# A change to a kernel

A Trainium2 kernel in raw Bass. Each change is traced through the code before it is run; then its result is given, and at the end why.

## The inputs

From the reference program:

~~~python
kernel_name = 'mk_gnn_ffn_d2_gnn_r8_4e0767'
~~~

The reference program's inputs, by name, type and shape:

~~~text
x: float32 [1250, 512]
src: int32 [20000]
dst: int32 [20000]
edge_attr_4: float32 [20000, 4]
edge_attr_8: float32 [20000, 8]
edge_weight: float32 [20000]
L0_gnn_weight: float32 [512, 512]
L0_gnn_bias: float32 [512]
L0_ffn_ln1_g: float32 [512]
L0_ffn_ln1_b: float32 [512]
L0_ffn_wq: float32 [512, 512]
L0_ffn_wk: float32 [512, 512]
L0_ffn_wv: float32 [512, 512]
L0_ffn_wo: float32 [512, 512]
L0_ffn_ln2_g: float32 [512]
L0_ffn_ln2_b: float32 [512]
L0_ffn_wr: float32 [512, 64]
L0_ffn_w1: float32 [64, 512, 256]
L0_ffn_b1: float32 [64, 256]
L0_ffn_w2: float32 [64, 256, 512]
L0_ffn_b2: float32 [64, 512]
L1_gnn_W_up0: float32 [128, 128]
L1_gnn_W_up1: float32 [128, 128]
L1_gnn_W_mlp1: float32 [8, 64]
L1_gnn_W_mlp2: float32 [64, 64]
L1_gnn_W_mlp3: float32 [64, 64]
L1_gnn_W_mlp4: float32 [64, 512]
L1_gnn_W_out0: float32 [256, 128]
L1_gnn_W_out1: float32 [256, 128]
L1_ffn_router_w1: float32 [128, 512]
L1_ffn_router_b1: float32 [128]
L1_ffn_router_w2: float32 [8, 128]
L1_ffn_router_b2: float32 [8]
L1_ffn_norm_s_w: float32 [512]
L1_ffn_norm_s_b: float32 [512]
L1_ffn_norm_t_w: float32 [512]
L1_ffn_norm_t_b: float32 [512]
L1_ffn_sp_in_w: float32 [4, 1536, 512]
L1_ffn_sp_in_b: float32 [4, 1536]
L1_ffn_sp_out_w: float32 [4, 512, 512]
L1_ffn_sp_out_b: float32 [4, 512]
L1_ffn_tq_w: float32 [4, 512, 512]
L1_ffn_tq_b: float32 [4, 512]
L1_ffn_tk_w: float32 [4, 512, 512]
L1_ffn_tk_b: float32 [4, 512]
L1_ffn_tv_w: float32 [4, 512, 512]
L1_ffn_tv_b: float32 [4, 512]
L1_ffn_tp_w: float32 [4, 512, 512]
L1_ffn_tp_b: float32 [4, 512]
L1_ffn_cross_in_w: float32 [1536, 512]
L1_ffn_cross_in_b: float32 [1536]
L1_ffn_cross_out_w: float32 [512, 512]
L1_ffn_cross_out_b: float32 [512]
L1_ffn_norm_mlp_w: float32 [512]
L1_ffn_norm_mlp_b: float32 [512]
L1_ffn_mlp_w1: float32 [2048, 512]
L1_ffn_mlp_b1: float32 [2048]
L1_ffn_mlp_w2: float32 [512, 2048]
L1_ffn_mlp_b2: float32 [512]
~~~

## The kernel

This version passes the check below. Parts that the changes do not touch are left out, as marked.

~~~python
from contextlib import ExitStack, contextmanager
import numpy as np
import concourse.bass as bass
from concourse import mybir
F32 = mybir.dt.float32
BF16 = mybir.dt.bfloat16
I32 = mybir.dt.int32
U32 = mybir.dt.uint32
ALU = mybir.AluOpType
ACT = mybir.ActivationFunctionType
AX = mybir.AxisListType.X
N = 1250
D = 512
TN = 125
NT = N // TN
DC = D // 128
# ... lines 17 to 31 stand in the diff
HD = D // HEADS
EXPERTS = 64
CAP = 2 * (N * 2 // EXPERTS)
CAPW = 96
FF = 256
MLP = 4 * D
EPS = 1e-5
SILU_GAIN = 1.679177
COLS = [slice(0, 512), slice(512, 1024), slice(1024, N)]
PCOL = {}
# ... lines 42 to 51 left out
def stage(nc, *names):
    sems = [nc.alloc_semaphore(f"{n}_{nc.next_id()}") for n in names]
    with nc.Block() as block:
        yield (block, *sems)
    nc.clear_and_free_semaphores(sems)
    nc.all_engine_barrier()
class Chain:
    def __init__(self, eng, sem):
        self.eng, self.sem, self.n = eng, sem, 0
    def mark(self, ins):
        self.n += 1
        ins.then_inc(self.sem, 1)
    def step(self, ins):
        self.mark(ins)
        self.eng.wait_ge(self.sem, self.n)
    def join(self):
        self.eng.wait_ge(self.sem, self.n)
def tiles_of(dram):
    return dram.rearrange("(i p) d -> p i d", p=TN)
def make_constants(nc, c):
    with stage(nc, "made", "loaded") as (block, made, loaded):
        @block.sync
        def _(sp):
            sp.dma_start(c.pcol[:, :], c.pcol_d).then_inc(loaded, 16)
            sp.wait_ge(loaded, 16)
        @block.gpsimd
        def _(pool):
            own = Chain(pool, made)
            pool.memset(c.ident[:, :], 0.0).then_inc(made, 1)
# ... lines 81 to 83 left out
            pool.memset(c.mean_col[:, :], 1.0 / N).then_inc(made, 1)
            pool.iota(c.iota_i[:, :], [[1, 256]], base=0, channel_multiplier=0).then_inc(made, 1)
            pool.iota(c.node_i[:, :], [[TN, NT]], base=0, channel_multiplier=1).then_inc(made, 1)
            own.n = 7
            own.join()
            own.mark(pool.affine_select(out=c.ident[:, :], in_=c.ident[:, :], compare_op=ALU.not_equal,
                                        fill=1.0, base=0, pattern=[[-1, 128]], channel_multiplier=1))
            own.mark(pool.affine_select(out=c.lower[:, :], in_=c.lower[:, :], compare_op=ALU.is_gt,
                                        fill=0.0, base=0, pattern=[[1, 128]], channel_multiplier=-1))
            own.mark(pool.affine_select(out=c.causal[:, :], in_=c.causal[:, :], compare_op=ALU.is_ge,
                                        fill=-3.0e38, base=0, pattern=[[-1, 2 * TN]], channel_multiplier=1))
# ... lines 95 to 102 stand in the diff
        ready = x is not None
        x = x if ready else sb("ln_x", [TN, NT, D])
        y = sb("ln_y", [TN, NT, D])
        z = sb("ln_z", [TN, NT, D]) if double else y
        stats = sb("ln_stats", [TN, NT, 6])
        mv = sb("ln_mv", [TN, NT, 2])
# ... lines 109 to 121 stand in the diff
                n = 0
                if not ready:
                    for s, h in zip((loaded, loaded2), halves):
                        sp.dma_start(x[:, h, :], tiles_of(src)[:, h, :]).then_inc(s, 16)
                elif src is not None:
                    sp.dma_start(tiles_of(src), x[:, :, :]).then_inc(stored, 16)
                    n += 16
                if first_out is not None:
                    sp.wait_ge(normed, NT)
                    sp.dma_start(tiles_of(first_out), y[:, :, :]).then_inc(stored, 16)
                    n += 16
                if last_out is not None:
                    sp.wait_ge(normed, NT * len(passes))
                    sp.dma_start(tiles_of(last_out), z[:, :, :]).then_inc(stored, 16)
                    n += 16
                if n:
                    sp.wait_ge(stored, n)
            @block.vector
            def _(dve):
                own = Chain(dve, own_s)
                for k, (a, b) in enumerate(passes):
                    for i in range(NT):
                        if k == 0 and not ready:
                            dve.wait_ge(loaded if i < NT // 2 else loaded2, 16)
# ... lines 146 to 168 left out
            def _(act):
                for k in range(len(passes)):
                    act.wait_ge(var, k + 1)
                    act.activation(root[:, :], root[:, :], ACT.Sqrt).then_inc(rooted, 1)
                if targets:
                    d, g, b = targets[0]
                    for i in range(NT):
                        act.wait_ge(turned, i + 1)
# ... lines 177 to 183 left out
                        ins.then_inc(copied, 1)
            @block.tensor
            def _(pe):
                if targets:
                    for i in range(NT):
                        pe.wait_ge(normed, NT * (len(passes) - 1) + i + 1)
                        if i >= 4:
                            pe.wait_ge(copied, i - 3)
                            if len(targets) > 1:
                                pe.wait_ge(copied2, i - 3)
# ... lines 194 to 265 stand in the diff
    OC = MLP // 128
    CH = [(g, o) for g in range(len(groups)) for o in range(OC)]
    first = lambda g: groups[g][0] * TN
    pieces = [[(0, 500), (500, 750)], [(0, 500)]]
    GN = len(groups[0]) * TN
    with ExitStack() as ctx:
        sb = lambda name, shape, dt=F32: ctx.enter_context(nc.sbuf_tensor(f"{name}_{nc.next_id()}", shape, dt))
# ... lines 273 to 279 left out
        res = sb("ml_res", [TN, NT, D])
# ... lines 281 to 283 left out
        py = ctx.enter_context(nc.psum_tensor(f"ml_py_{nc.next_id()}", [128, 6, 512], F32))
        with stage(nc, "w_in0", "w_in1", "parts_in", "with_part", "with_bias", "s_high", "s_low", "w_high", "w_low",
# ... lines 286 to 288 left out
            w_in = (w_in0, w_in1)
# ... lines 290 to 313 left out
            def _(pool):
                pool.wait_ge(parts_in, 48)
                for i in range(NT):
                    pool.tensor_tensor(res[:, i, :], res[:, i, :], part[:, i, :], ALU.add).then_inc(with_part, 1)
                    pool.wait_ge(with_part, i + 1)
                    pool.tensor_tensor(res[:, i, :], res[:, i, :], b2[:, :], ALU.add).then_inc(with_bias, 1)
                    pool.wait_ge(with_bias, i + 1)
            @block.tensor
            def _(pe):
                pe.wait_ge(s_high, DC)
                pe.wait_ge(s_low, DC)
                for n in range(len(CH) + 1):
                    if n < len(CH):
# ... lines 327 to 331 left out
                        for m, (a, b) in enumerate(pieces[g]):
                            terms = [(w, x, k) for w, x in ((w1_hi, s_hi), (w1_hi, s_lo), (w1_lo, s_hi)) for k in range(DC)]
# ... lines 334 to 337 left out
                    if n >= 1:
# ... lines 339 to 344 left out
                        for i in range(len(groups[g])):
                            terms = ((h_hi, w2_hi), (h_hi, w2_lo), (h_lo, w2_hi))
# ... lines 347 to 405 left out
def attention(nc, c, q_src, kv_src, out_t, wq_d, wk_d, wv_d, bq_d, bk_d, scratch, causal=False, pick=None, send=None,
              save=None, early=None, after=None):
    biased = bq_d is not None
    F32R = mybir.dt.float32r
    PAIRS_ = HEADS // 2
# ... lines 411 to 414 left out
        sb = new(ctx)
# ... lines 416 to 420 left out
        sb = new(main)
# ... lines 422 to 425 left out
        bias = sb("at_bias", [128, 2, PAIRS_])
# ... lines 427 to 434 left out
        rows = lambda t, n: t.rearrange("p (k n) -> p k n", k=n)
# ... lines 436 to 472 left out
        w_d = {"k": wk_d, "v": wv_d, "q": wq_d}
# ... lines 474 to 799 left out
    w_high, w_low, o_high, o_low, bias_in = sems
# ... lines 801 to 830 left out
def out_tokens(nc, c, o_t, w, y, residual_d, bv_d=None, bias_d=None):
    F32R = mybir.dt.float32r
    with ExitStack() as ctx:
        sb = lambda name, shape, dt=F32: ctx.enter_context(nc.sbuf_tensor(f"{name}_{nc.next_id()}", shape, dt))
        w_hi, w_lo = (sb(f"ot_w{n}", [128, DC, D], F32R) for n in range(2))
        o_hi, o_lo = (sb(f"ot_o{n}", [128, DC, N], F32R) for n in range(2))
        res = y
        bias = sb("ot_bias", [TN, D]) if bias_d is not None else None
        bv = sb("ot_bv", [128, DC]) if bv_d is not None else None
        ps = ctx.enter_context(nc.psum_tensor(f"ot_ps_{nc.next_id()}", [128, 8, 512], F32))
        with stage(nc, "bv_in", "bias_in", "res_in", "res_in2", "w_high", "w_low", "o_high", "o_low", "with_bias", "summed",
# ... lines 842 to 845 left out
            def _(sp):
                if bv is not None:
                    sp.dma_start(bv[:, :], bv_d(None)).then_inc(bv_in, 16)
                if bias is not None:
                    sp.dma_start(bias[:, :], bias_d.to_broadcast((TN, D))).then_inc(bias_in, 16)
                sp.dma_start(res[:, 0:4, :], tiles_of(residual_d)[:, 0:4, :]).then_inc(res_in, 16)
                sp.dma_start(res[:, 4:NT, :], tiles_of(residual_d)[:, 4:NT, :]).then_inc(res_in2, 16)
            if bias is not None:
                @block.gpsimd
                def _(pool):
                    pool.wait_ge(bias_in, 16)
                    for i in range(NT):
                        pool.wait_ge(res_in if i < 4 else res_in2, 16)
                        pool.tensor_tensor(res[:, i, :], res[:, i, :], bias[:, :], ALU.add).then_inc(with_bias, 1)
                    pool.wait_ge(with_bias, NT)
            @block.scalar
            def _(act):
                high(act)
            @block.tensor
            def _(pe):
                for i in range(NT):
# ... lines 867 to 869 left out
                    terms = [(a, b, k) for a, b in ((o_hi, w_hi), (o_lo, w_hi), (o_hi, w_lo)) for k in range(DC)]
# ... lines 871 to 894 left out
def out_features(nc, c, o_t, w, bv_d, bias_d, pick, residual_d=None):
    F32R = mybir.dt.float32r
    with ExitStack() as ctx:
        sb = lambda name, shape, dt=F32: ctx.enter_context(nc.sbuf_tensor(f"{name}_{nc.next_id()}", shape, dt))
        w_hi, w_lo = (sb(f"of_w{n}", [128, DC, D], F32R) for n in range(2))
        o_hi, o_lo = (sb(f"of_o{n}", [128, DC, N], F32R) for n in range(2))
        res = sb("of_res", [128, DC, N]) if residual_d is not None else None
        bias = sb("of_bias", [128, DC])
        bv = sb("of_bv", [128, DC])
        ps = ctx.enter_context(nc.psum_tensor(f"of_ps_{nc.next_id()}", [128, 8, 512], F32))
        with stage(nc, "bv_in", "bias_in", "res_in0", "res_in1", "res_in2", "w_high", "w_low", "o_high", "o_low", "summed",
# ... lines 906 to 908 left out
            res_in = (res_in0, res_in1, res_in2)
            items = [(n, o) for n in range(len(CHUNKS)) for o in range(DC)]
            @block.sync
            def _(sp):
                e = sp.value_load(pick, min_val=0, max_val=3)
                sp.dma_start(bv[:, :], bv_d(e)).then_inc(bv_in, 16)
                sp.dma_start(bias[:, :], bias_d(e)).then_inc(bias_in, 16)
                if res is not None:
                    for n, (a, b) in enumerate(CHUNKS):
                        sp.dma_start(res[:, :, a:b], residual_d[:, :, a:b]).then_inc(res_in[n], 16)
                sp.wait_ge(bias_in, 16)
            @block.scalar
            def _(act):
                high(act)
            @block.tensor
            def _(pe):
                for x, (n, o) in enumerate(items):
# ... lines 926 to 928 left out
                    terms = [(a, b, k) for a, b in ((o_hi, w_hi), (o_lo, w_hi), (o_hi, w_lo)) for k in range(DC)]
# ... lines 930 to 936 left out
                    ins.then_inc(summed, 1)
            @block.vector
            def _(dve):
# ... lines 940 to 942 left out
                dve.wait_ge(bias_in, 16)
                for x, (n, o) in enumerate(items):
# ... lines 945 to 947 left out
                    dve.wait_ge(summed, x + 1)
                    cur = ps[:, x % 8, 0:cb - ca]
                    if res is None:
                        ins = dve.tensor_scalar(o_t[:, o, ca:cb], cur, bias[:, o:o + 1], None, ALU.add)
                    else:
                        if o == 0:
                            dve.wait_ge(res_in[n], 16)
# ... lines 955 to 967 stand in the diff
        rows_i = rows[:, :, :].bitcast(I32)
        other = sb("so_other", [TN, EC], I32)
        w = sb("so_w", [TN, EC])
        a4 = sb("so_a4", [TN, EC * 4])
        a8 = sb("so_a8", [TN, EC * 8])
        zero = sb("so_zero", [128, ns * ROW])
# ... lines 974 to 985 left out
        slot = sb("so_slot", [TN, EC])
        part_i = sb("so_parti", [TN, EC], I32)
        tile_i = sb("so_tilei", [TN, EC], I32)
        many = ns * TE // unit
        base = sb("so_base", [128, many])
        ps = ctx.enter_context(nc.psum_tensor(f"so_ps_{nc.next_id()}", [128, 8, 512], F32))
# ... lines 992 to 999 stand in the diff
                sp.dma_start(other[:, :], other_d.rearrange("(p t) -> p t", p=TN)).then_inc(loaded, 16)
                sp.dma_start(w[:, :], w_d.rearrange("(p t) -> p t", p=TN)).then_inc(loaded, 16)
                sp.dma_start(a4[:, :], row3(a4_d)).then_inc(loaded, 16)
# ... lines 1003 to 1008 stand in the diff
                pe.wait_ge(hot, NT)
                for n, j, m in banks:
                    pe.matmul(ps[:, n, 0:m * EC], c.ones[0:TN, :], oh[:, j:j + m, :].rearrange("p a b -> p (a b)"),
                              start=True, stop=True).then_inc(counted, 1)
# ... lines 1013 to 1018 stand in the diff
                own = Chain(dve, own_s)
                dve.wait_ge(loaded, 80)
                own.mark(dve.tensor_copy(rows_i[:, :, 0], other[:, :]))
                own.mark(dve.tensor_copy(rows[:, :, 2], w[:, :]))
                own.mark(dve.memset(rows[:, :, 3], 0.0))
                own.mark(dve.tensor_copy(rows[:, :, 4:8], a4[:, :].rearrange("p (t c) -> p t c", c=4)))
# ... lines 1025 to 1032 left out
                for j in range(NT):
                    dve.tensor_scalar(oh[:, j, :], bucket[:, :], float(j), None, ALU.is_equal).then_inc(hot, 1)
                for n, j, m in banks:
                    dve.wait_ge(counted, n + 1)
# ... lines 1037 to 1058 left out
                dve.wait_ge(counted, 8)
# ... lines 1060 to 1066 left out
                own.join()
                own.step(dve.tensor_reduce(slot[:, :], val[:, :, :].rearrange("p j t -> p t j"), AX, ALU.add))
                own.step(dve.tensor_copy(slot_i[:, :], slot[:, :]))
                own.mark(dve.tensor_scalar(part_i[:, :], slot_i[:, :], TE - 1, None, ALU.bitwise_and))
                own.mark(dve.tensor_scalar(tile_i[:, :], slot_i[:, :], TE.bit_length() - 1, None, ALU.arith_shift_right))
                own.join()
# ... lines 1073 to 1147 stand in the diff
        wr = sb("rt_w", [128, DC, EXPERTS])
        b2 = sb("rt_b2", [EXPERTS, D])
        logit = sb("rt_logit", [TN, NT, EXPERTS])
        probs = sb("rt_probs", [TN, NT, EXPERTS])
        small = sb("rt_small", [TN, 4, NT])
# ... lines 1153 to 1155 left out
        hot = sb("rt_hot", [TN, 2, NT, EXPERTS], BF16)
        both = sb("rt_both", [TN, NT, EXPERTS], BF16)
        before = sb("rt_before", [TN, NT, EXPERTS])
        mine = sb("rt_mine", [TN, NT, EXPERTS])
        pos = sb("rt_pos", [TN, 2, NT])
        keep = sb("rt_keep", [TN, 2, NT])
        place = sb("rt_place", [TN, 2, NT, CAP])
# ... lines 1163 to 1166 left out
        ps = ctx.enter_context(nc.psum_tensor(f"rt_ps_{nc.next_id()}", [128, 8, 512], F32))
        turn_bank = (0, 1, 5)
        with stage(nc, "loaded", "own", "logits", "shifted", "exps", "hot_ready", "ranked", "named_ready", "tokens",
# ... lines 1170 to 1173 left out
            def _(sp):
                sp.dma_start(wr[:, :, :], wr_d).then_inc(loaded, 16)
                sp.dma_start(b2[:, :], b2_d).then_inc(loaded, 16)
                sp.dma_start(part[:, :, :], tiles_of(part_d)).then_inc(part_in, 16)
                prefetch(sp, fetched)
            @block.gpsimd
            def _(pool):
                pool.wait_ge(part_in, 16)
                for i in range(NT):
                    pool.tensor_tensor(acc[:, i, :], acc[:, i, :], part[:, i, :], ALU.add).then_inc(both_in, 1)
                    pool.wait_ge(both_in, i + 1)
            @block.tensor
            def _(pe):
# ... lines 1187 to 1193 left out
                for i in range(NT):
                    dst = ps[0:TN, 2 + i // 8, EXPERTS * (i % 8):EXPERTS * (i % 8) + EXPERTS]
# ... lines 1196 to 1215 left out
            def _(act):
                act.wait_ge(shifted, 1)
                act.activation(probs[:, :, :], logit[:, :, :], ACT.Exp).then_inc(exps, 1)
                for n in range(-(-NT // 4)):
                    m = min(4, NT - 4 * n)
                    act.wait_ge(turned, n + 1)
                    act.activation(spread_t[:, 4 * n:4 * n + m, :],
                                   ps[0:EXPERTS, turn_bank[n], 0:TN * m].rearrange("p (a b) -> p a b", b=TN), ACT.Copy)\
                        .then_inc(copied, 1)
# ... lines 1225 to 1289 left out
def load_expert(sp, w1, w2, w1_d, w2_d, slot, e, sem):
    for dst, src in ((w1, w1_d), (w2, w2_d)):
        src = src.rearrange("e (k p) f -> p e k f", p=128)[:, bass.ds(e, 1), :, :].rearrange("p e k f -> p (e k) f")
# ... lines 1293 to 1297 left out
def run_experts(nc, c, z_d, slot_tok, w1, w2, w1_d, w2_d, y_d):
    TURN, XS = 32, 8
    MC = FF // 128
    with ExitStack() as ctx:
        sb = lambda name, shape, dt=F32: ctx.enter_context(nc.sbuf_tensor(f"{name}_{nc.next_id()}", shape, dt))
        ids = sb("mo_ids", [CAP, EXPERTS], I32)
# ... lines 1304 to 1311 left out
        py = ctx.enter_context(nc.psum_tensor(f"mo_py_{nc.next_id()}", [128, 2, 512], F32))
        with stage(nc, "ready") as (block, ready):
            @block.vector
            def _(dve):
                dve.tensor_copy(ids[:, :], slot_tok[:, :]).then_inc(ready, 1)
                dve.memset(x_t[:, :, :, :], 0.0).then_inc(ready, 1)
                dve.wait_ge(ready, 2)
# ... lines 1319 to 1325 left out
                def _(sp):
                    for e in range(loads):
                        sp.wait_ge(y_sum, e + 1)
                        load_expert(sp, w1, w2, w1_d, w2_d, e % SLOTS, g * TURN + (e + SLOTS), w_in[e % SLOTS])
                    for s in range(SLOTS):
                        sp.wait_ge(w_in[s], 32 * (loads // SLOTS))
# ... lines 1332 to 1418 left out
        sb = lambda name, shape, dt=F32: ctx.enter_context(nc.sbuf_tensor(f"{name}_{nc.next_id()}", shape, dt))
        ids = sb("cb_ids", [TN, 2, NT], I32)
        got = sb("cb_got", [TN, NT, 2, D])
        rows = y_d.rearrange("e s d -> (e s) d")
        with stage(nc, "ready", "added", *(f"got{i}" for i in range(NT))) as (block, ready, added, *got_s):
            @block.gpsimd
            def _(pool):
                pool.wait_ge(ready, 1)
                for i in range(NT):
                    for k in range(2):
                        pool.indirect_dma_start(got[:, i, k, :], None, rows,
                                                bass.IndirectOffsetOnAxis(ap=ids[:, k, i:i + 1], axis=0))\
                            .then_inc(got_s[i], 16)
# ... lines 1432 to 1453 left out
        sb = lambda name, shape, dt=F32: ctx.enter_context(nc.sbuf_tensor(f"{name}_{nc.next_id()}", shape, dt))
        edges = sb("em_edges", [128, NS1, ROW])
# ... lines 1456 to 1463 left out
        ps = ctx.enter_context(nc.psum_tensor(f"em_ps_{nc.next_id()}", [128, 8, 512], F32))
        with stage(nc, "zeroed", "loaded", "wts", "packed") as (block, zeroed, loaded, wts, packed):
            @block.vector
            def _(dve):
                dve.memset(w1[:, :, :], 0.0).then_inc(zeroed, 1)
                dve.memset(w2[:, :], 0.0).then_inc(zeroed, 1)
                dve.memset(w3[:, :, :], 0.0).then_inc(zeroed, 1)
                dve.wait_ge(loaded, 16)
                dve.tensor_copy(attr[:, :, :], edges[:, :, 8:16]).then_inc(packed, 1)
                dve.wait_ge(packed, 1)
# ... lines 1474 to 1570 left out
            def _(sp):
                for g in range(GROUPS):
                    sp.wait_ge(low, 4 * (g + 1))
                    sp.dma_start(h_d[g, :, :], both[:, g % 2, :, :].rearrange("p q n -> p (q n)").bitcast(F32)).then_inc(st[g % 2], 16)
                sp.wait_ge(st0, 16 * ((GROUPS + 1) // 2))
                sp.wait_ge(st1, 16 * (GROUPS // 2))
def up_project(nc, c, x_t, up_d, out_d):
    with ExitStack() as ctx:
        sb = lambda name, shape, dt=F32: ctx.enter_context(nc.sbuf_tensor(f"{name}_{nc.next_id()}", shape, dt))
        up = sb("up_w", [128, 2, 128])
        y = sb("up_y", [TN, NT, D])
        ps = ctx.enter_context(nc.psum_tensor(f"up_ps_{nc.next_id()}", [128, 4, 512], F32))
        with stage(nc, "loaded", "summed", "copied", "stored") as (block, loaded, summed, copied, stored):
            @block.sync
            def _(sp):
                for n in range(2):
                    sp.dma_start(up[:, n, :], up_d[n]).then_inc(loaded, 16)
                for i in range(NT):
                    sp.wait_ge(copied, i + 1)
                    sp.dma_start(tiles_of(out_d)[:, i, :], y[:, i, :]).then_inc(stored, 16)
                sp.wait_ge(stored, 16 * NT)
            @block.tensor
            def _(pe):
                pe.wait_ge(loaded, 32)
                for i in range(NT):
                    if i >= 4:
                        pe.wait_ge(copied, i - 3)
                    for k in range(4):
                        ins = pe.matmul(ps[0:TN, i % 4, 128 * k:128 * k + 128], x_t[:, k, TN * i:TN * i + TN],
                                        up[:, min(k, 1), :], start=True, stop=True)
                    ins.then_inc(summed, 1)
            @block.scalar
            def _(act):
                for i in range(NT):
                    act.wait_ge(summed, i + 1)
                    act.activation(y[:, i, :], ps[0:TN, i % 4, :], ACT.Copy, scale=128 ** -0.5).then_inc(copied, 1)
def graph_sum1(nc, c, table_d, tile_base, nodes_d, h_d, w4_d, out0_d, out1_d, x):
    F32R = mybir.dt.float32r
    HR, GR, MR, OR = 3, 10, 3, 4
    with ExitStack() as ctx:
        sb = lambda name, shape, dt=F32: ctx.enter_context(nc.sbuf_tensor(f"{name}_{nc.next_id()}", shape, dt))
        acc = sb("g1_acc", [TN, NT, 2 * D])
        wo = sb("g1_wo", [128, 2, 2, 128])
        with ExitStack() as inner:
            sb2 = lambda name, shape, dt=F32: inner.enter_context(nc.sbuf_tensor(f"{name}_{nc.next_id()}", shape, dt))
# ... lines 1616 to 1774 left out
            def _(act):
                for i in range(NT):
                    act.wait_ge(turned, i + 1)
                    if i >= 2:
                        act.wait_ge(summed, i - 1)
                    for k in range(8):
                        ins = act.activation(acc_t[:, i % 2, k, :], p8[:, 2 * (i % 2) + k // 4, TN * (k % 4):TN * (k % 4) + TN],
                                             ACT.Copy, scale=gain * (3 ** -0.5 if k == 7 else 1.0))
                    ins.then_inc(copied, 1)
            @block.vector
            def _(dve):
                for i in range(NT):
                    dve.wait_ge(summed, i + 1)
                    dve.tensor_tensor(x[:, i, 0:128], x[:, i, 0:128], po[0:TN, i % 2, 0:128], ALU.add).then_inc(left, 1)
                    xm = x[:, i, 128:512].rearrange("p (v m) -> p m v", m=3)
                    dve.tensor_tensor(xm, xm, po[0:TN, i % 2, 128:512].rearrange("p (m v) -> p m v", m=3),
                                      ALU.add).then_inc(added, 1)
                dve.wait_ge(left, NT)
                dve.wait_ge(added, NT)
def pick_experts(nc, c, x_d, w1_d, w2_d, b2_d, picked):
    with ExitStack() as ctx:
        sb = lambda name, shape, dt=F32: ctx.enter_context(nc.sbuf_tensor(f"{name}_{nc.next_id()}", shape, dt))
# ... lines 1797 to 1806 left out
        ps = ctx.enter_context(nc.psum_tensor(f"ro_ps_{nc.next_id()}", [128, 3, 512], F32))
# ... lines 1808 to 1810 left out
            def _(sp):
                sp.dma_start(x[:, :, :], tiles_of(x_d)).then_inc(loaded, 16)
                sp.dma_start(w1[:, :, :], w1_d).then_inc(loaded, 16)
                sp.dma_start(w2[:, :], w2_d).then_inc(loaded, 16)
                sp.dma_start(b2[:, :], b2_d).then_inc(loaded, 16)
# ... lines 1816 to 1830 left out
            def _(act):
                act.wait_ge(h_sum, 1)
                act.activation(hid[:, :], ps[:, 1, 0:1], ACT.Gelu, bias=c.pcol[:, PCOL["rt_b1"]]).then_inc(h_ready, 1)
                act.wait_ge(shifted, 1)
                act.activation(row[:, 1, :], row[:, 0, :], ACT.Exp).then_inc(exps, 1)
# ... lines 1836 to 1859 left out
def program(nc, a, out):
    dram = lambda name, shape, dt=F32: nc.dram_tensor(name, shape, dt, kind="Internal").ap()
    rows = lambda name: dram(name, [N, D])
    kview = lambda w: w.rearrange("(k p) o -> p k o", p=128)
    c = Core()
    with ExitStack() as ctx:
        sb = lambda name, shape, dt=F32: ctx.enter_context(nc.sbuf_tensor(name, shape, dt))
        c.pcol_d = a["pcol"]
        c.pcol = sb("pcol", [128, NPCOL])
        c.ident = sb("ident", [128, 128])
# ... lines 1870 to 1875 left out
        c.iota = sb("iota", [128, 256])
        c.node = sb("node", [128, NT])
        base0 = sb("base0", [1, NS], I32)
        base1 = sb("base1", [1, PAIRS], I32)
# ... lines 1880 to 1882 left out
        table0, table1 = dram("table0", [128 * NS, ROW]), dram("table1", [128 * NS1, ROW])
        place = lambda key, other, *to, **more: place_edges(
            nc, c, a[key], a[other], a["edge_weight"], a["edge_attr_4"], a["edge_attr_8"], *to, **more)
        support, x1, xa, z2 = (rows(n) for n in ("support", "x1", "xa", "z2"))
        y_moe = dram("y_moe", [EXPERTS, CAP, D])
        scratch = (dram("q_parts", [2, HEADS // 2, 128, N]), dram("k_parts", [2, HEADS // 2, 128, N]),
                   dram("inverse", [3 * HEADS // 2, 2, 4 * TN]), dram("w_out", [128, DC, D]))
        hold = lambda: nc.sbuf_tensor(f"x_sb_{nc.next_id()}", [TN, NT, D], F32, side="right")
# ... lines 1891 to 1906 stand in the diff
            def out0(wo):
                late[0] = late0.enter_context(hold())
                out_tokens(nc, c, s_t, wo, late[0], xa)
            halves = [lambda e, half, w=a[f"L0_ffn_w{n}"]: kview(w)[:, :, 256 * half:256 * half + 256] for n in "qkv"]
            attention(nc, c, s_t, s_t, s_t, *halves, None, None, scratch, send=(table1, rows1, slots1),
                      early=lambda e: kview(a["L0_ffn_wo"]), after=out0)
            x_sb = late[0]
# ... lines 1914 to 1924 left out
        with nc.sbuf_tensor("n1_t", [128, DC, N], F32) as n_t:
            normalize(nc, c, None, x=x_sb, targets=[(n_t, None, None)],
                      column=lambda k: slice(0, 128) if k == 0 else slice(128 + k - 1, 512, 3))
# ... lines 1928 to 1932 left out
        with ExitStack() as acts:
            s_t = acts.enter_context(nc.sbuf_tensor("s1_t", [128, DC, N], F32))
            with nc.sbuf_tensor("t1_t", [128, DC, N], F32) as t_t:
                normalize(nc, c, x4, x=x_sb, first_out=xc, double=True,
                          targets=[(s_t, col("ns_w"), col("ns_b")), (t_t, col("nt_w"), col("nt_b"))])
# ... lines 1938 to 1961 left out
                x_sb = late[1]
# ... lines 1963 to 2006 left out
~~~

## The check

Each version is built for the chip and then run in the instruction-level simulator with its race detector on. The run must end, and the outputs must be finite and agree with the reference within bounds. A version can fail by a data race, a semaphore race, a deadlock, NaN or inf, wrong values, a read of memory that it has not written, or a refusal by the build. The simulator fills memory that was never written with NaN and refuses most reads of bytes that still belong to an earlier tile. The race detector takes semaphore waits and drains, with what follows from them, as order. Queue order serves between TensorE's matmuls and transposes, except in the row-tile case below; on another engine it does not order a compute instruction's write after an earlier compute instruction's read, whatever the distance. It also counts as data races, when nothing orders them, two engines on one PSUM bank and 32-partition quadrant, reads included; two matmuls from different row tiles of one tiling mode into one bank and quadrant; and two Pool instructions in which different Q7 cores both read or both write the same 16 partitions, the cores being counted from each operand's start partition. A wait on an engine's compute instruction covers its earlier compute instructions. Most reads of SBUF or PSUM bytes last written under another tensor's name are refused, padding included.

## Change 1, to the kernel above

~~~diff
--- before.py
+++ after.py
@@ -17,15 +17,12 @@
 E = 20000
 EC = E // TN
 TE = 128
-GE = 14
-GL = 6 * GE
-NS = -(-((E + NT * (TE - 1)) // TE) // GL) * GL
+NS = (E + NT * (TE - 1)) // TE
 PAIRS = (E + NT * (2 * TE - 1)) // (2 * TE)
 NS1 = 2 * PAIRS
 G1E = 16
 GROUPS = NS1 // G1E
 assert NS1 % G1E == 0
-TURNS = NS // GL
 RING = 8
 ROW = 16
 HEADS = 8
@@ -95,8 +92,7 @@
             own.mark(pool.tensor_copy(c.iota[:, :], c.iota_i[:, :]))
             own.mark(pool.tensor_copy(c.node[:, :], c.node_i[:, :]))
             own.join()
-def normalize(nc, c, src, x=None, first_out=None, last_out=None, double=False, targets=(), column=None,
-              send=None, columns=()):
+def normalize(nc, c, src, x=None, first_out=None, last_out=None, double=False, targets=(), column=None):
     column = column or (lambda k: slice(128 * k, 128 * k + 128))
     with ExitStack() as ctx:
         sb = lambda name, shape, dt=F32: ctx.enter_context(nc.sbuf_tensor(f"{name}_{nc.next_id()}", shape, dt))
@@ -109,13 +105,9 @@
         root = sb("ln_root", [TN, NT])
         ps = ctx.enter_context(nc.psum_tensor(f"ln_ps_{nc.next_id()}", [128, 4, 512], F32))
         passes = [(x, y), (y, z)] if double else [(x, y)]
-        with stage(nc, "loaded", "loaded2", "own", "var", "rooted", "normed", "turned", "copied", "stored", "copied2",
-                   "sent") as (
-                block, loaded, loaded2, own_s, var, rooted, normed, turned, copied, stored, copied2, sent):
-            if send is not None:
-                @block.gpsimd
-                def _(pool):
-                    send_edges(pool, send, columns, sent)
+        with stage(nc, "loaded", "loaded2", "own", "var", "rooted", "normed", "turned", "copied", "stored",
+                   "copied2") as (
+                block, loaded, loaded2, own_s, var, rooted, normed, turned, copied, stored, copied2):
             halves = [slice(0, NT // 2), slice(NT // 2, NT)]
             @block.sync
             def _(sp):
@@ -194,72 +186,6 @@
                         for k in range(DC):
                             ins = pe.transpose(ps[:, i % 4, TN * k:TN * k + TN], z[:, i, column(k)], c.ident[0:TN, 0:TN])
                         ins.then_inc(turned, 1)
-def project_tokens(nc, c, src_t, nk, w_d, out_d, bias_d=None, residuals=(), width=D, send=None, columns=(), y=None):
-    with ExitStack() as ctx:
-        sb = lambda name, shape, dt=F32: ctx.enter_context(nc.sbuf_tensor(f"{name}_{nc.next_id()}", shape, dt))
-        w = sb("pt_w", [128, nk, width])
-        res = [sb("pt_res", [TN, 2, width]) for _ in residuals]
-        keep = y is not None
-        y = y if keep else sb("pt_y", [TN, 2, width])
-        bias = sb("pt_bias", [TN, width]) if bias_d is not None else None
-        ps = ctx.enter_context(nc.psum_tensor(f"pt_ps_{nc.next_id()}", [128, 4, 512], F32))
-        with stage(nc, "weights", "res0", "res1", "summed", "added", "st0", "st1", "own", "sent") as (
-                block, weights, res0, res1, summed, added, st0, st1, own_s, sent):
-            if send is not None:
-                @block.gpsimd
-                def _(pool):
-                    send_edges(pool, send, columns, sent)
-            res_in = (res0, res1)
-            st = (st0, st1)
-            per = 16 * len(residuals)
-            @block.sync
-            def _(sp):
-                for k in range(0, nk, 4):
-                    sp.dma_start(w[:, k:k + 4, :], w_d[:, k:k + 4, :]).then_inc(weights, 16)
-                if bias is not None:
-                    sp.dma_start(bias[:, :], bias_d.to_broadcast((TN, width))).then_inc(weights, 16)
-                for i in range(NT + 1):
-                    if i < NT and residuals:
-                        if i >= 2:
-                            sp.wait_ge(added, i - 1)
-                        for r, d in zip(res, residuals):
-                            sp.dma_start(r[:, i % 2, :], tiles_of(d)[:, i, :]).then_inc(res_in[i % 2], 16)
-                    if i >= 1 and not keep:
-                        sp.wait_ge(added, i)
-                        sp.dma_start(tiles_of(out_d)[:, i - 1, :], y[:, (i - 1) % 2, :]).then_inc(st[(i - 1) % 2], 16)
-                for s in () if keep else st:
-                    sp.wait_ge(s, 16 * NT // 2)
-            @block.tensor
-            def _(pe):
-                pe.wait_ge(weights, 16 * (nk // 4 + (bias is not None)))
-                for i in range(NT):
-                    if i >= 4:
-                        pe.wait_ge(added, i - 3)
-                    for k in range(nk):
-                        ins = pe.matmul(ps[0:TN, i % 4, 0:width], src_t[:, k, TN * i:TN * i + TN], w[:, k, :],
-                                        start=(k == 0), stop=(k == nk - 1))
-                    ins.then_inc(summed, 1)
-            @block.vector
-            def _(dve):
-                own = Chain(dve, own_s)
-                dve.wait_ge(weights, 16 * (nk // 4 + (bias is not None)))
-                for i in range(NT):
-                    dve.wait_ge(summed, i + 1)
-                    if residuals:
-                        dve.wait_ge(res_in[i % 2], per * (i // 2 + 1))
-                    if i >= 2 and not keep:
-                        dve.wait_ge(st[i % 2], 16 * (i // 2))
-                    terms = ([bias[:, :]] if bias is not None else []) + [r[:, i % 2, :] for r in res]
-                    cur = ps[0:TN, i % 4, 0:width]
-                    out = y[:, i if keep else i % 2, :]
-                    if not terms:
-                        ins = dve.tensor_copy(out, cur)
-                    for n, t in enumerate(terms):
-                        ins = dve.tensor_tensor(out, cur, t, ALU.add)
-                        cur = out
-                        if n < len(terms) - 1:
-                            own.step(ins)
-                    ins.then_inc(added, 1)
 def mlp(nc, c, src_t, w1_d, w2_d, b1, b2_d, parts, out_d):
     F32R = mybir.dt.float32r
     groups = [range(0, 6), range(6, NT)]
@@ -955,13 +881,7 @@
                         ins = dve.scalar_tensor_tensor(o_t[:, o, ca:cb], cur, bias[:, o:o + 1], res[:, o, ca:cb], ALU.add, ALU.add)
                     ins.then_inc(added, 1)
                 dve.wait_ge(added, len(items))
-def send_edges(pool, send, columns, sent):
-    table_d, rows, slots = send
-    for t in columns:
-        pool.indirect_dma_start(table_d, bass.IndirectOffsetOnAxis(ap=slots[:, t:t + 1], axis=0),
-                                rows[:, t, :], None).then_inc(sent, 16)
-    pool.wait_ge(sent, 16 * len(columns))
-def place_edges(nc, c, key_d, other_d, w_d, a4_d, a8_d, table_d, tile_base, rows, slot_i, ns, unit, send=None, columns=()):
+def place_edges(nc, c, key_d, other_d, w_d, a4_d, a8_d, table_d, tile_base, rows, slot_i, ns, unit, rest=None):
     with ExitStack() as ctx:
         sb = lambda name, shape, dt=F32: ctx.enter_context(nc.sbuf_tensor(f"{name}_{nc.next_id()}", shape, dt))
         key = sb("so_key", [TN, EC], I32)
@@ -992,8 +912,12 @@
         B = 3 * EC
         banks = [(n, 3 * n, min(3, NT - 3 * n)) for n in range(-(-NT // 3))]
         row3 = lambda d: d.rearrange("(p t) c -> p (t c)", p=TN)
-        with stage(nc, "loaded", "own", "zeroed", "hot", "counted", "placed", "filled", "sent") as (
-                block, loaded, own_s, zeroed, hot, counted, placed, filled, sent):
+        with stage(nc, "loaded", "own", "zeroed", "hot", "counted", "placed", "filled", *(rest.signals if rest else ())) as (
+                block, loaded, own_s, zeroed, hot, counted, placed, filled, *more):
+            if rest:
+                rest.take(ps, *more)
+                block.gpsimd(rest.gpsimd)
+                block.scalar(rest.scalar)
             @block.sync
             def _(sp):
                 sp.dma_start(key[:, :], key_d.rearrange("(p t) -> p t", p=TN)).then_inc(loaded, 16)
@@ -1003,6 +927,8 @@
                 sp.dma_start(a8[:, :], row3(a8_d)).then_inc(loaded, 16)
                 sp.wait_ge(zeroed, 1)
                 sp.dma_start(table_d.rearrange("(p t) c -> p (t c)", p=128), zero[:, :]).then_inc(filled, 16)
+                if rest:
+                    rest.sync(sp)
                 sp.wait_ge(filled, 16)
             @block.tensor
             def _(pe):
@@ -1013,6 +939,8 @@
                 for n, j, m in banks:
                     pe.matmul(ps[0:TN, 4 + n, 0:m * EC], c.lower[0:TN, 0:TN],
                               oh[:, j:j + m, :].rearrange("p a b -> p (a b)"), start=True, stop=True).then_inc(counted, 1)
+                if rest:
+                    rest.tensor(pe)
             @block.vector
             def _(dve):
                 dve.memset(zero[:, :], 0.0).then_inc(zeroed, 1)
@@ -1073,75 +1001,149 @@
                 dve.scalar_tensor_tensor(slot_i[:, :], part_i[:, :], float(ns), tile_i[:, :],
                                          ALU.mult, ALU.add).then_inc(placed, 1)
                 dve.wait_ge(placed, 1)
-            if send is not None:
-                @block.gpsimd
-                def _(pool):
-                    send_edges(pool, send, columns, sent)
-def graph_sum0(nc, c, table_d, tile_base, support_d, x_d, bias_d, acc, send, columns):
-    with ExitStack() as ctx:
+                if rest:
+                    rest.vector(dve)
+HOT = 16
+FIRST_EDGES = 24
+class FirstLayer:
+    signals = ("x_in0", "x_in1", "w_in", "bias_in", "own", "var", "rooted", "normed", "turned", "t_copied", "p_sum", "p_out",
+               "stored0", "stored1", "biased", "sent", "edges_in0", "edges_in1", "hot_ready", "summed", "added",
+               *(f"got{i}" for i in range(RING)))
+    def __init__(self, nc, c, ctx, x_d, w_d, bias_d, support_d, table_d, tile_base, rows, slots, acc):
         sb = lambda name, shape, dt=F32: ctx.enter_context(nc.sbuf_tensor(f"{name}_{nc.next_id()}", shape, dt))
-        bias = sb("g0_bias", [TN, D])
-        edges = sb("g0_edges", [128, GL, ROW])
-        got = sb("g0_got", [128, RING, D])
-        hot = sb("g0_hot", [128, GL, TN])
-        ps = ctx.enter_context(nc.psum_tensor(f"g0_ps_{nc.next_id()}", [128, 4, 512], F32))
-        with stage(nc, "loaded", "own", "sent") as (block, loaded, own_s, sent):
-            @block.gpsimd
-            def _(pool):
-                send_edges(pool, send, columns, sent)
-            @block.sync
-            def _(sp):
-                sp.dma_start(acc[:, :, :], tiles_of(x_d)).then_inc(loaded, 16)
-                sp.dma_start(bias[:, :], bias_d.to_broadcast((TN, D))).then_inc(loaded, 16)
-            @block.vector
-            def _(dve):
-                dve.wait_ge(loaded, 32)
-                for i in range(NT):
-                    dve.tensor_tensor(acc[:, i, :], acc[:, i, :], bias[:, :], ALU.add).then_inc(own_s, 1)
-                dve.wait_ge(own_s, NT)
-        table = table_d.rearrange("(p t) c -> p t c", p=128)
-        with nc.Fori(0, TURNS) as g:
-            with stage(nc, "loaded", "hot_ready", "summed", "added", *(f"got{i}" for i in range(RING))) as (
-                    block, loaded, hot_ready, summed, added, *got_s):
-                @block.sync
-                def _(sp):
-                    sp.dma_start(edges[:, :, :], table[:, bass.ds(g * GL, GL), :]).then_inc(loaded, 16)
-                    sp.wait_ge(loaded, 16)
-                @block.gpsimd
-                def _(pool):
-                    pool.wait_ge(loaded, 16)
-                    ids = edges[:, :, :].bitcast(I32)
-                    for i in range(GL):
-                        if i >= RING:
-                            pool.wait_ge(summed, i - RING + 1)
-                        pool.indirect_dma_start(got[:, i % RING, :], None, support_d,
-                                                bass.IndirectOffsetOnAxis(ap=ids[:, i, 0:1], axis=0))\
-                            .then_inc(got_s[i % RING], 16)
-                @block.vector
-                def _(dve):
-                    dve.wait_ge(loaded, 16)
-                    for i in range(GL + 4):
-                        if i < GL:
-                            dve.tensor_scalar(hot[:, i, :], c.iota[:, 0:TN], edges[:, i, 1:2], edges[:, i, 2:3],
-                                              ALU.is_equal, ALU.mult).then_inc(hot_ready, 1)
-                        if i >= 4:
-                            t = i - 4
-                            at = dve.value_load(tile_base[0:1, bass.ds(g * GL + t, 1)], min_val=0, max_val=NT - 1)
-                            dve.wait_ge(summed, t + 1)
-                            if t:
-                                dve.wait_ge(added, t)
-                            dst = acc[:, bass.ds(at, 1), :].rearrange("p a b -> p (a b)")
-                            dve.tensor_tensor(dst, dst, ps[0:TN, t % 4, :], ALU.add).then_inc(added, 1)
-                    dve.wait_ge(added, GL)
-                @block.tensor
-                def _(pe):
-                    for i in range(GL):
-                        pe.wait_ge(hot_ready, i + 1)
-                        pe.wait_ge(got_s[i % RING], 16 * (i // RING + 1))
-                        if i >= 4:
-                            pe.wait_ge(added, i - 3)
-                        pe.matmul(ps[0:TN, i % 4, :], hot[:, i, :], got[:, i % RING, :], start=True, stop=True)\
-                            .then_inc(summed, 1)
+        self.c, self.x_d, self.w_d, self.bias_d, self.support_d, self.acc = c, x_d, w_d, bias_d, support_d, acc
+        self.table, self.table_d, self.tile_base = table_d.rearrange("(p t) c -> p t c", p=128), table_d, tile_base
+        self.rows, self.slots = rows, slots
+        self.y = sb("ln_y", [TN, NT, D])
+        self.stats, self.mv, self.root = sb("ln_stats", [TN, NT, 6]), sb("ln_mv", [TN, NT, 2]), sb("ln_root", [TN, NT])
+        self.n_t = sb("pt_nt", [128, 2, DC, TN])
+        self.w = sb("pt_w", [128, DC, D])
+        self.p = sb("pt_y", [TN, 2, D])
+        self.bias = sb("g0_bias", [TN, D])
+        self.edges = sb("g0_edges", [128, NS, ROW])
+        self.got = sb("g0_got", [128, RING, D])
+        self.hot = sb("g0_hot", [128, HOT, TN])
+    def take(self, ps, x_in0, x_in1, w_in, bias_in, own, var, rooted, normed, turned, t_copied, p_sum, p_out, stored0, stored1, biased, sent,
+             edges_in0, edges_in1, hot_ready, summed, added, *got_in):
+        self.ps = ps
+        self.x_in, self.w_in, self.bias_in, self.own_s, self.var, self.rooted = (x_in0, x_in1), w_in, bias_in, own, var, rooted
+        self.normed, self.turned, self.t_copied, self.p_sum, self.p_out = normed, turned, t_copied, p_sum, p_out
+        self.stored, self.biased, self.sent, self.edges_in = (stored0, stored1), biased, sent, (edges_in0, edges_in1)
+        self.hot_ready, self.summed, self.added, self.got_in = hot_ready, summed, added, got_in
+    def wait_edges(self, eng, i):
+        if i == 0:
+            eng.wait_ge(self.edges_in[0], 16)
+        if i == FIRST_EDGES:
+            eng.wait_ge(self.edges_in[1], 16)
+    def sync(self, sp):
+        for n, h in enumerate((slice(0, NT // 2), slice(NT // 2, NT))):
+            sp.dma_start(self.acc[:, h, :], tiles_of(self.x_d)[:, h, :]).then_inc(self.x_in[n], 16)
+        sp.dma_start(self.w[:, :, :], self.w_d).then_inc(self.w_in, 16)
+        sp.dma_start(self.bias[:, :], self.bias_d.to_broadcast((TN, D))).then_inc(self.bias_in, 16)
+        for i in range(NT):
+            sp.wait_ge(self.p_out, i + 1)
+            sp.dma_start(tiles_of(self.support_d)[:, i, :], self.p[:, i % 2, :]).then_inc(self.stored[i % 2], 16)
+        sp.wait_ge(self.sent, 16 * EC)
+        for n, t in enumerate((slice(0, FIRST_EDGES), slice(FIRST_EDGES, NS))):
+            sp.dma_start(self.edges[:, t, :], self.table[:, t, :]).then_inc(self.edges_in[n], 16)
+    def gpsimd(self, pool):
+        for t in range(EC):
+            pool.indirect_dma_start(self.table_d, bass.IndirectOffsetOnAxis(ap=self.slots[:, t:t + 1], axis=0),
+                                    self.rows[:, t, :], None).then_inc(self.sent, 16)
+        ids = self.edges[:, :, :].bitcast(I32)
+        for st in self.stored:
+            pool.wait_ge(st, 16 * NT // 2)
+        for i in range(NS):
+            self.wait_edges(pool, i)
+            if i >= RING:
+                pool.wait_ge(self.summed, i - RING + 1)
+            pool.indirect_dma_start(self.got[:, i % RING, :], None, self.support_d,
+                                    bass.IndirectOffsetOnAxis(ap=ids[:, i, 0:1], axis=0)).then_inc(self.got_in[i % RING], 16)
+    def tensor(self, pe):
+        ps = self.ps
+        def turn(i):
+            pe.wait_ge(self.normed, i + 1)
+            if i >= 2:
+                pe.wait_ge(self.t_copied, i - 1)
+            for k in range(DC):
+                ins = pe.transpose(ps[:, i % 2, TN * k:TN * k + TN], self.y[:, i, 128 * k:128 * k + 128],
+                                   self.c.ident[0:TN, 0:TN])
+            ins.then_inc(self.turned, 1)
+        pe.wait_ge(self.w_in, 16)
+        turn(0)
+        for i in range(NT):
+            if i + 1 < NT:
+                turn(i + 1)
+            pe.wait_ge(self.t_copied, i + 1)
+            if i >= 2:
+                pe.wait_ge(self.p_out, i - 1)
+            for k in range(DC):
+                ins = pe.matmul(ps[0:TN, 2 + i % 2, :], self.n_t[:, i % 2, k, :], self.w[:, k, :], start=(k == 0),
+                                stop=(k == DC - 1))
+            ins.then_inc(self.p_sum, 1)
+        for i in range(NS):
+            pe.wait_ge(self.hot_ready, i + 1)
+            pe.wait_ge(self.got_in[i % RING], 16 * (i // RING + 1))
+            if i >= 4:
+                pe.wait_ge(self.added, i - 3)
+            pe.matmul(ps[0:TN, 4 + i % 4, :], self.hot[:, i % HOT, :], self.got[:, i % RING, :], start=True, stop=True)\
+                .then_inc(self.summed, 1)
+    def scalar(self, act):
+        ps = self.ps
+        act.wait_ge(self.var, 1)
+        act.activation(self.root[:, :], self.root[:, :], ACT.Sqrt).then_inc(self.rooted, 1)
+        def keep(i):
+            act.wait_ge(self.turned, i + 1)
+            if i >= 2:
+                act.wait_ge(self.p_sum, i - 1)
+            act.activation(self.n_t[:, i % 2, :, :], ps[:, i % 2, 0:DC * TN].rearrange("p (k n) -> p k n", k=DC), ACT.Copy)\
+                .then_inc(self.t_copied, 1)
+        keep(0)
+        for i in range(NT):
+            if i + 1 < NT:
+                keep(i + 1)
+            act.wait_ge(self.p_sum, i + 1)
+            if i >= 2:
+                act.wait_ge(self.stored[i % 2], 16 * (i // 2))
+            act.activation(self.p[:, i % 2, :], ps[0:TN, 2 + i % 2, :], ACT.Copy).then_inc(self.p_out, 1)
+    def vector(self, dve):
+        ps = self.ps
+        acc, root, mv = self.acc, self.root, self.mv
+        own = Chain(dve, self.own_s)
+        for i in range(NT):
+            dve.wait_ge(self.x_in[2 * i // NT], 16)
+            own.mark(dve.bn_stats(self.stats[:, i, :], acc[:, i, :]))
+        own.join()
+        for i in range(NT):
+            own.mark(dve.bn_aggr(mv[:, i, :], self.stats[:, i, :]))
+        own.join()
+        dve.tensor_scalar(root[:, :], mv[:, :, 1], EPS, None, ALU.add).then_inc(self.var, 1)
+        dve.wait_ge(self.rooted, 1)
+        own.step(dve.reciprocal(root[:, :], root[:, :]))
+        for i in range(NT):
+            dve.tensor_scalar(self.y[:, i, :], acc[:, i, :], mv[:, i, 0:1], root[:, i:i + 1], ALU.subtract, ALU.mult)\
+                .then_inc(self.normed, 1)
+        dve.wait_ge(self.normed, NT)
+        dve.wait_ge(self.bias_in, 16)
+        for i in range(NT):
+            dve.tensor_tensor(acc[:, i, :], acc[:, i, :], self.bias[:, :], ALU.add).then_inc(self.biased, 1)
+        dve.wait_ge(self.biased, NT)
+        for i in range(NS + 4):
+            if i < NS:
+                self.wait_edges(dve, i)
+                if i >= HOT:
+                    dve.wait_ge(self.summed, i - HOT + 1)
+                dve.tensor_scalar(self.hot[:, i % HOT, :], self.c.iota[:, 0:TN], self.edges[:, i, 1:2], self.edges[:, i, 2:3],
+                                  ALU.is_equal, ALU.mult).then_inc(self.hot_ready, 1)
+            t = i - 4
+            if t >= 0:
+                at = dve.value_load(self.tile_base[0:1, t:t + 1], min_val=0, max_val=NT - 1)
+                dve.wait_ge(self.summed, t + 1)
+                if t:
+                    dve.wait_ge(self.added, t)
+                dst = acc[:, bass.ds(at, 1), :].rearrange("p a b -> p (a b)")
+                dve.tensor_tensor(dst, dst, ps[0:TN, 4 + t % 4, :], ALU.add).then_inc(self.added, 1)
+        dve.wait_ge(self.added, NS)
 def route_tokens(nc, c, xn_t, wr_d, b2_d, slot_tok, y_row, gate, part_d, acc, prefetch):
     with ExitStack() as ctx:
         sb = lambda name, shape, dt=F32: ctx.enter_context(nc.sbuf_tensor(f"{name}_{nc.next_id()}", shape, dt))
@@ -1891,16 +1893,15 @@
         with ExitStack() as layer0:
             s0 = lambda name, shape, dt=F32: layer0.enter_context(nc.sbuf_tensor(name, shape, dt))
             rows1, slots1 = s0("rows1", [TN, EC, ROW]), s0("slots1", [TN, EC], I32)
-            s_t = s0("s0_t", [128, DC, N])
             with hold() as x_sb:
-                with nc.sbuf_tensor("rows0", [TN, EC, ROW], F32) as rows0, nc.sbuf_tensor("slots0", [TN, EC], I32) as slots0:
-                    send0 = (table0, rows0, slots0)
+                with ExitStack() as first:
+                    rows0 = first.enter_context(nc.sbuf_tensor("rows0", [TN, EC, ROW], F32))
+                    slots0 = first.enter_context(nc.sbuf_tensor("slots0", [TN, EC], I32))
                     place("src", "dst", table0, base0, rows0, slots0, NS, TE)
-                    place("dst", "src", table1, base1, rows1, slots1, NS1, 2 * TE, send=send0, columns=range(0, 36))
-                    with nc.sbuf_tensor("n0_t", [128, DC, N], F32) as n_t:
-                        normalize(nc, c, a["x"], targets=[(n_t, None, None)], send=send0, columns=range(36, 80))
-                        project_tokens(nc, c, n_t, DC, kview(a["L0_gnn_weight"]), support, send=send0, columns=range(80, 121))
-                    graph_sum0(nc, c, table0, base0, support, a["x"], a["L0_gnn_bias"], x_sb, send0, range(121, EC))
+                    layer = FirstLayer(nc, c, first, a["x"], kview(a["L0_gnn_weight"]), a["L0_gnn_bias"], support, table0, base0,
+                                       rows0, slots0, x_sb)
+                    place("dst", "src", table1, base1, rows1, slots1, NS1, 2 * TE, rest=layer)
+                s_t = s0("s0_t", [128, DC, N])
                 normalize(nc, c, x1, x=x_sb, first_out=xa, double=True, targets=[(s_t, col("ln1_g"), col("ln1_b"))])
             late0, late1 = ExitStack(), ExitStack()
             late = [None, None]
~~~

### Trace

1. The diff, hunk by hunk.
 - Constants: GE, GL and TURNS go; NS gets a new formula.
 - `normalize`: loses `send`, `columns`, the Pool block and semaphore `sent`.
 - `project_tokens`, `send_edges`, `graph_sum0`: removed.
 - `place_edges`: takes `rest`, adds its signals, passes on its 8-bank `ps`, and appends code on all five engines.
 - `FirstLayer`: new SBUF tensors y, stats, mv, root, n_t, w, p, bias, edges, got and hot, 29 semaphores, all PSUM banks through `ps`.
 - `program`: builds the layer in a stack `first`, and allocates `s_t` after it closes.

2. Sizes. EC = 160 and 20000 + 10*127 = 21270, so NS = 166 (before: 168). Ten buckets padded to 128 need at most floor(21270/128) = 166 tiles, so no slot overflows. `base0` is [1, 166] and the last `tile_base[0:1, 165:166]` is inside. NS1 stays 176. `edges` is cut 0:24 and 24:166.

3. Names and signals. `signals` has 21 names plus got0..7, in the same order as the parameters of `take`; `block, loaded, ..., filled, *more` receives 8 + 29 items. `range(RING)` in the class body reads a global, which is legal. `rest.take` runs before any engine body. Does a leftover caller need `send_edges` or `project_tokens`? No printed caller remains. `attention` keeps its own `send`, but its use of it is among the lines left out, so nothing can be rested on it.

4. Space. FirstLayer per partition: 20480 + 240 + 80 + 40 + 4000 + 8192 + 4096 + 2048 + 10624 + 16384 + 8000 = 74184 bytes. With x_sb 20480, rows/slots twice 10880, this is 116424. Printed `place_edges` tensors add roughly 23 KB (zero is 11264). Some lines of allocations are left out, so no total can be formed, but about 65 KB remain of the roughly 208 KiB for them and the constants. `s_t` (20000) no longer overlaps this. `first` closes before `s_t` is entered, and x_sb lies on the right side, so the stack order is kept.

5. PSUM handover. Counts use banks 0..3 and `lower` uses 4..7; DVE reads them before `placed`. Could the first transpose into bank 0 meet a DVE read? `turn(0)` waits `normed` 1, which a later DVE instruction raises, and waiting on that covers the earlier reads. Banks 2, 3 and 4..7 are touched later on the same PE queue, so the same wait serves. ACT reads only after `turned`.

6. Statistics. `x_in[2*i//NT]` gives 0 for i = 0..4 and 1 for 5..9, matching the two loads. `own.join()` stands between bn_stats and bn_aggr, and again before the EPS add. Then var, Sqrt, `rooted`, and `own.step(reciprocal)`: each same-engine read has its semaphore. The Trainium skill warns in its VectorE page that a pipeline drain does not protect a same-engine read-after-write of a [P,1] scalar; the step's wait does. Bias is added to acc only after `normed` 10 and `bias_in` 16, so y's reads are finished.

7. Projection loop.
 - PE: turn 0, turn 1, `t_copied` 1, matmul 0; at i=1, turn 2 waits `t_copied` 1, covering the bank 0 read.
 - ACT: keep(0), keep(1), `p_sum` 1, p_out 1; keep(2) waits `p_sum` 1, covering n_t slot 0's use by matmul 0.
 - i=2: PE waits `p_out` 1 before bank 2 is reused. ACT waits stored[0] 16 before p slot 0 is rewritten.
 - i=9: PE waits `p_out` 8, ACT waits stored[1] 64, both reached by four earlier stores of that parity.
 - The two engines wait only on earlier trips, so there is no cycle. SP stores after `p_out` i+1; its earlier loads are issued without waiting on this chain.
 n_t receives 128 partitions by 4*125 columns, all transposed; the p matmuls write 125 partitions by 512.

8. Scatter and edge load. Table0's zero fill and rows0/slots0 belong to the previous stage, ended by its barrier. Pool issues 160 scatters from rows0, while DVE writes rows1; the two are live at once, so their bytes differ. SP waits `sent` 2560, which is every increment, before reading table0. The DMA page of the Trainium skill warns that partial counts on a shared semaphore prove nothing; this wait takes the full total. Could SP's wait block Pool? Pool's scatters come first and need nothing from SP. The SP final wait on `filled` stays.

9. Gather. Pool waits both `stored` at 80, that is 5 stores each, so all of `support` has landed. It then waits `edges_in0` at i=0 and `edges_in1` at i=24. At i=8 it waits `summed` 1 before got slot 0 is rewritten; at 165 it waits 158, matmul 157 being the last user of slot 5. PE at 165 waits got_in[5] 16*21 = 336; indices 5, 13, ..., 165 are 21 gathers. Each gather on one semaphore follows a matmul that had waited for the previous one, so counts never mix. Unfilled slots are zero rows: id 0, weight 0.

10. Accumulation. DVE at i=16 waits `summed` 1 before hot slot 0 is rewritten; at 165 it waits 150. It has by then added up to t=160, so PE, which needs `added` i-3, is not stuck. Trip i=4: hot 4, then t=0 waits `summed` 1, adds, added=1; PE's matmul 4 into bank 4 needs added 1. At i=165 PE needs added 162, and DVE adds t=161 in trip 165, after its hot 165; the wait is met. The last trips, 166..169, add t=162..165. Between adds `added` t orders the read-modify-write of acc, whatever `at` is. PE's next bank differs from DVE's current one until that `added`.

11. Is the DVE hot write a read of missing edges? `wait_edges(dve, i)` holds it at 0 and 24. Does `value_load` 166 times run out of registers? The earlier body already unrolled 84 of them in one loop; the printed code names no limit, and the count is only a small residual doubt. Operands are legal: Pool touches SBUF and DRAM only, the DVE add has one PSUM input, matmul outputs are one 512-column bank.

12. Stage end. Gathers are all waited by PE, scatters by SP, stores by Pool, acc updates by `added` 166. So the semaphore clear has no outstanding increment. In the main program x_sb is complete before `normalize`, and `s_t` is written there as a target.

13. Weighing. No fault appears on any printed schedule. The riskiest new access is the reuse of `place_edges` PSUM banks by transposes and edge sums; `pe.wait_ge(self.normed, i + 1)` closes it, with `added` i-3 for later trips. Residual doubt lies in space, registers and unprinted callers. The forecast is a pass.

Verdict before the run: it passes the check (chance of passing: 80 in 100).

### Result

The version passed the check. It also gave the right result on a Trainium2 chip.

## Why change 1 passed

A near version failed with a semaphore race:

~~~text
SemaphoreRace: Activation (I-1527) waits for semaphore $119 stored_349 >= 16, which can be met by SP (I-1581) (incremented it to 16) and also by SP (I-1583) (incremented it to 32): on hardware the wait may pass after either.
~~~

From that version to this one (the hunks that bear on the fault; one other is left out):

~~~diff
--- before.py
+++ after.py
@@ -1008,5 +1008,5 @@
 class FirstLayer:
     signals = ("x_in0", "x_in1", "w_in", "bias_in", "own", "var", "rooted", "normed", "turned", "t_copied", "p_sum", "p_out",
-               "stored", "biased", "sent", "edges_in0", "edges_in1", "hot_ready", "summed", "added",
+               "stored0", "stored1", "biased", "sent", "edges_in0", "edges_in1", "hot_ready", "summed", "added",
                *(f"got{i}" for i in range(RING)))
     def __init__(self, nc, c, ctx, x_d, w_d, bias_d, support_d, table_d, tile_base, rows, slots, acc):
@@ -1024,10 +1024,10 @@
         self.got = sb("g0_got", [128, RING, D])
         self.hot = sb("g0_hot", [128, HOT, TN])
-    def take(self, ps, x_in0, x_in1, w_in, bias_in, own, var, rooted, normed, turned, t_copied, p_sum, p_out, stored, biased, sent,
+    def take(self, ps, x_in0, x_in1, w_in, bias_in, own, var, rooted, normed, turned, t_copied, p_sum, p_out, stored0, stored1, biased, sent,
              edges_in0, edges_in1, hot_ready, summed, added, *got_in):
         self.ps = ps
         self.x_in, self.w_in, self.bias_in, self.own_s, self.var, self.rooted = (x_in0, x_in1), w_in, bias_in, own, var, rooted
         self.normed, self.turned, self.t_copied, self.p_sum, self.p_out = normed, turned, t_copied, p_sum, p_out
-        self.stored, self.biased, self.sent, self.edges_in = stored, biased, sent, (edges_in0, edges_in1)
+        self.stored, self.biased, self.sent, self.edges_in = (stored0, stored1), biased, sent, (edges_in0, edges_in1)
         self.hot_ready, self.summed, self.added, self.got_in = hot_ready, summed, added, got_in
     def wait_edges(self, eng, i):
@@ -1043,5 +1043,5 @@
         for i in range(NT):
             sp.wait_ge(self.p_out, i + 1)
-            sp.dma_start(tiles_of(self.support_d)[:, i, :], self.p[:, i % 2, :]).then_inc(self.stored, 16)
+            sp.dma_start(tiles_of(self.support_d)[:, i, :], self.p[:, i % 2, :]).then_inc(self.stored[i % 2], 16)
         sp.wait_ge(self.sent, 16 * EC)
         for n, t in enumerate((slice(0, FIRST_EDGES), slice(FIRST_EDGES, NS))):
@@ -1104,5 +1105,5 @@
             act.wait_ge(self.p_sum, i + 1)
             if i >= 2:
-                act.wait_ge(self.stored, 16 * (i - 1))
+                act.wait_ge(self.stored[i % 2], 16 * (i // 2))
             act.activation(self.p[:, i % 2, :], ps[0:TN, 2 + i % 2, :], ACT.Copy).then_inc(self.p_out, 1)
     def vector(self, dve):
~~~

The easiest place to break is the reuse of the two slots of `self.p`. SP issues a store per tile behind `self.p_out`, while ACT overwrites slot `i % 2` two tiles later.

In the near version all stores raised one semaphore and ACT waited `self.stored, 16 * (i - 1)`. At i=2 that is 16. ACT had already copied tile 1, so `p_out` 2 let SP issue the second store before ACT waited. Either store could then supply the 16. The message says this: `stored_349 >= 16` can be met by SP (I-1581) or SP (I-1583). The message prints no tiles, but the counts 16 and 32 are those of the first two stores in SP's loop, tiles 0 and 1. ACT could overwrite slot 0 while store 0 still read it. The DMA page of the Trainium skill gives the rule: when two DMAs in flight share a semaphore, a wait for less than their total can pass before the earlier one has landed; use one per in-flight slot.

Here `.then_inc(self.stored[i % 2], 16)` and `act.wait_ge(self.stored[i % 2], 16 * (i // 2))` provide that. At i=2 only store 0 can raise `stored0`, because store 2 needs `p_out` 3, raised by the ACT copy behind this very wait. At i=9 ACT waits 64 on `stored1`, raised by stores 1, 3, 5 and 7; store 9 needs `p_out` 10.

The trace in hindsight. Step 7 decided it only in part: it gave the right waits on `stored`, but never asked whether two stores in flight could meet one value, an argument made for gathers in step 9.

Step 4, "about 65 KB remain": about 212,800 - 116424 - 23136 leaves about 73,200 bytes.

Step 7, "both reached by four earlier stores": only `stored1` 64 is; `p_out` 8 comes from eight ACT copies. Step 7, "wait only on earlier trips": in trip i ACT waits `turned` i+2 (in `keep(i + 1)`) and `p_sum` i+1, both raised in PE's same trip, and ACT also waits for SP's stores. PE's waits on ACT, `t_copied` i+1 included, are met by ACT's earlier trips or by `keep(0)` before them, so there is still no cycle.

Steps 3, 4 and 5 leaned on left-out lines about callers, space and the DVE's bank reads. The pass settles the doubts about space, registers and unprinted callers.

To carry over. When a double-buffered store loop is added, check whether the next slot's store can be issued before the reuse wait on the current slot; if it can, and is not ordered after the completion of the current slot's store, a wait on a shared semaphore for less than the total of the stores that can be in flight will not do: wait for that total, or give each slot its own completion semaphore with its own count.
